# A change to a kernel

A Trainium2 kernel in raw Bass. Each change is traced through the code before it is run; then its result is given, and at the end why.

## The inputs

From the reference program:

~~~python
kernel_name = 'mk_seq_postln_d1_jaxref_r4_b829c3'
~~~

The reference program's inputs, by name, type and shape:

~~~text
L0_attn_x: float32 [8, 512, 256]
L0_attn_norm1_w: float32 [256]
L0_attn_norm1_b: float32 [256]
L0_attn_gate_w: float32 [256, 512]
L0_attn_gate_b: float32 [512]
L0_attn_state_w: float32 [256, 256]
L0_attn_state_b: float32 [256]
L0_attn_out_w: float32 [256, 256]
L0_attn_out_b: float32 [256]
L0_attn_norm2_w: float32 [256]
L0_attn_norm2_b: float32 [256]
L0_attn_mlp_w1: float32 [256, 1024]
L0_attn_mlp_b1: float32 [1024]
L0_attn_mlp_w2: float32 [1024, 256]
L0_attn_mlp_b2: float32 [256]
L0_ffn_ln_gamma: float32 [256]
L0_ffn_ln_beta: float32 [256]
L0_ffn_abel_w: float32 [256, 256]
L0_ffn_abel_b: float32 [256]
L0_ffn_moe_gate_w: float32 [256, 8]
L0_ffn_moe_gate_b: float32 [8]
L0_ffn_ew1: float32 [8, 256, 512]
L0_ffn_eb1: float32 [8, 512]
L0_ffn_ew2: float32 [8, 512, 256]
L0_ffn_eb2: float32 [8, 256]
L0_ffn_gens: float32 [3, 256, 256]
L0_ffn_gc_w: float32 [512, 1]
L0_ffn_gc_b: float32 [1]
~~~

## The kernel

This version passes the check below. Parts that the changes do not touch are left out, as marked.

~~~python
import concourse.bass as bass
from concourse import mybir
from contextlib import ExitStack
F32 = mybir.dt.float32
BF16 = mybir.dt.bfloat16
I32 = mybir.dt.int32
U32 = mybir.dt.uint32
ALU = mybir.AluOpType
ACT = mybir.ActivationFunctionType
AX = mybir.AxisListType
P = 128
BATCHES, TOKENS, D = 8, 512, 256
KC = D // P
TT = TOKENS // P
HID = 1024
HC = HID // P
EPS = 1e-5
NE, FE = 8, 512
FC = FE // P
NTILES = BATCHES * TT
SLOT = 256
ST = SLOT // P
QT = 2 * NTILES * P // SLOT + NE - 1
REGION = NTILES * P
HOME, FIRST, SECOND_W, MORE_W = D, D + 1, D + 2, D + 3
DG = D + 1
ROW = D + 8
TW = D + NE
NOWHERE = 1 << 20
def wait(eng, sem, value):
# ... lines 31 to 40 stand in the diff
    return last
GENS = 3
SQ_MAX = 20
R177 = 177.0 ** 0.5
C3 = 2.0 / 3.0
C1, C2 = C3 * (1 + R177) / 88, C3 * (1 + R177) / 352
C4 = (-271 + 29 * R177) / (315 * C3)
C5, C6 = 11 * (-1 + R177) / (1260 * C3), 11 * (-9 + R177) / (5040 * C3)
C7 = (89 - R177) / (5040 * C3 * C3)
CY2 = (857 - 58 * R177) / 630
def phase_a(nc, t, kept, scratch, added):
    (ident, gamma, beta, tef, tile_expert, tile_row, nowhere, turnmat) = [kept[n] for n in (
        "ident", "gamma", "beta", "tef", "tile_expert", "tile_row", "nowhere", "turnmat")]
    (words, w1_s, w2_s, ebias, eb1, gc_b, neg_half, eps_t) = [kept[n] for n in (
        "words", "w1_s", "w2_s", "ebias", "eb1", "gc_b", "neg_half", "eps_t")]
    ab_dram, abx_dram, zs_dram, eb_dram = scratch["abel"], scratch["abx"], scratch["zs"], scratch["eb"]
    ctx = ExitStack()
    with ctx:
        def sb(name, shape, dt=F32):
            return ctx.enter_context(nc.sbuf_tensor(name, shape, dt))
        def pb(name, shape, dt=F32):
            return ctx.enter_context(nc.psum_tensor(name, shape, dt))
        used = []
        def sem(name):
            used.append(ctx.enter_context(nc.semaphore(name)))
            return used[-1]
        taken = [0]
        def over_weights(n, dt=F32):
            at = taken[0]
            taken[0] += n
            return words[:, at:at + n].bitcast(dt) if dt != F32 else words[:, at:at + n]
        def tokens_of(x):
            return x.rearrange("p (t d) -> p t d", t=TT)
        def chunks_of(x):
            return x.rearrange("p (k n) -> p k n", k=KC)
        def split_of(x, k):
            return x.rearrange("p (s k n) -> p s k n", s=2, k=k)
        n1w, n1b = sb("n1w", [P, KC]), sb("n1b", [P, KC])
        n2w, n2b = sb("n2w", [P, KC]), sb("n2b", [P, KC])
        gate_b = sb("gate_b", [P, 2 * KC])
        state_b = sb("state_b", [P, KC])
        mlp_b1 = sb("mlp_b1", [P, HC])
        gc1_row = sb("gc1_row", [P, D])
        x1 = sb("x1", [P, TT, D])
        z2 = sb("z2", [P, TT, D])
        state_b_row = x1[:, 0]
        vectors = [(n1w, "n1w"), (n1b, "n1b"), (n2w, "n2w"), (n2b, "n2b"), (gate_b, "gate_b"),
                   (state_b, "state_b"), (mlp_b1, "mlp_b1"), (state_b_row, "state_b_row"), (gamma, "gamma"),
                   (beta, "beta"), (gc1_row, "gc1_row")]
        mean_w = sb("mean_w", [P, 2, KC, P], BF16)
        mlp_w1 = sb("mlp_w1", [P, 2, KC, HID], BF16)
        mlp_w2 = sb("mlp_w2", [P, 2, HC, D], BF16)
        z1 = tokens_of(over_weights(TT * D))
        xn = chunks_of(over_weights(KC * TOKENS))
        xn_s = split_of(over_weights(KC * TOKENS, BF16), KC)
        g, gg = [chunks_of(over_weights(KC * TOKENS)) for _ in range(2)]
        g_s, gg_s = [split_of(over_weights(KC * TOKENS, BF16), KC) for _ in range(2)]
        az, rz = [over_weights(TOKENS) for _ in range(2)]
        delta, decay = [over_weights(TOKENS) for _ in range(2)]
        u, q, y = [chunks_of(over_weights(KC * TOKENS)) for _ in range(3)]
        y_s = split_of(over_weights(KC * TOKENS, BF16), KC)
        gate_w = split_of(over_weights(KC * 2 * D, BF16), KC)
        state_w, out_w = [split_of(over_weights(KC * D, BF16), KC) for _ in range(2)]
        x_ob = tokens_of(over_weights(TT * D))
        weights = [(gate_w, "gate_w", KC, 2 * D), (state_w, "state_w", KC, D), (out_w, "out_w", KC, D),
                   (mlp_w1, "mlp_w1", KC, HID), (mlp_w2, "mlp_w2", HC, D)]
        staged = sb("staged", [P, 2, TT * DG + TT * D])
        mean_full = z2[:, 0].rearrange("p (k n) -> p k n", k=KC)
        mean_col = sb("mean_col", [P, KC])
        mean_b = sb("mean_b", [P, 1])
        tok_f = sb("tok_f", [P, KC, TW])
        tok_h = sb("tok_h", [P, KC, TW + NE], BF16)
        tok_l = sb("tok_l", [P, KC, TW], BF16)
        spare = [sb(f"raw{k}", [P, KC * FE])[:, :] for k in range(2)]
        tok_b = spare[0][0:1, 0:TW]
        tok_bl, bias2 = sb("tok_bl", [1, TW], BF16), sb("bias2", [2, TW + NE], BF16)
        tri, ones = sb("tri", [P, P], BF16), sb("ones", [P, P], BF16)
        ebase = sb("ebase", [P, NE], BF16)
        ones8 = sb("ones8", [P, NE])
        iota8i, iota8 = sb("iota8i", [P, NE], I32), sb("iota8", [P, NE])
# ... lines 121 to 129 left out
        xn2_s = sb("xn2_s", [P, 2, KC, TOKENS], BF16)
# ... lines 131 to 156 left out
        z4T_s = staged[:, 1, TT * DG:TT * DG + TT * D].bitcast(BF16).rearrange("p (k n) -> p k n", k=2 * KC)
# ... lines 158 to 178 left out
        bank = [pb(f"bank{k}", [P, 512]) for k in range(8)]
        def token_pair(k):
            return bank[k][:, :].rearrange("p (t d) -> p t d", t=2)
# ... lines 182 to 188 left out
        zT_done, xn_r, xn_head, xn_tail = [sem(n) for n in ("zT_done", "xn_r", "xn_head", "xn_tail")]
        gate_done, g_r, xg_r, g_head, g_tail, gg_head, gg_tail = [sem(n) for n in (
            "gate_done", "g_r", "xg_r", "g_head", "g_tail", "gg_head", "gg_tail")]
        zz_done, az_r, rz_r, ez_r, lz_r, delta_r, decay_r = [sem(n) for n in (
            "zz_done", "az_r", "rz_r", "ez_r", "lz_r", "delta_r", "decay_r")]
        u_done, b_done, u_r, q_r, y_r, y_head, y_tail = [sem(n) for n in (
            "u_done", "b_done", "u_r", "q_r", "y_r", "y_head", "y_tail")]
        out_done, x1_r = sem("out_done"), sem("x1_r")
# ... lines 197 to 199 left out
        z2T_done, xn2_r, xn2_head, xn2_tail = [sem(n) for n in ("z2T_done", "xn2_r", "xn2_head", "xn2_tail")]
        m_done, hf_r, h_head, h_tail, o_done, v_r = [sem(n) for n in (
            "m_done", "hf_r", "h_head", "h_tail", "o_done", "v_r")]
# ... lines 203 to 205 left out
        z4T_done, z4T_head, z4T_tail, ab_done, gelu_r, part_r, abx_r, abx_stored = [sem(n) for n in (
            "z4T_done", "z4T_head", "z4T_tail", "ab_done", "gelu_r", "part_r", "abx_r", "abx_stored")]
# ... lines 208 to 224 left out
        def fold_bank(m):
            return bank[(0, 1, 5, 4)[m % 4] if m < 4 * FC else (6, 7, 0, 1, 5, 4)[(m - 4 * FC) % 6]]
        def branch_bank(j, n):
            return bank[(2, 3, 6, 7)[n] if j == LAST else n]
        def turn_banks(j):
            return (6, 7) if j == LAST else (2, 3)
        def mat(k):
            return bank[k][:, :].rearrange("p (c d) -> p c d", c=KC)
        block = ctx.enter_context(nc.Block())
        @block.sync
        def _(sp):
# ... lines 236 to 238 left out
            def lay_biases(i, par):
                wait(sp, x1_r, 2 * i)
                sp.dma_start(x_ob[:, :, :], row4("out_b_row")).then_inc(ob_set, 16)
                wait(sp, v_r, 2 * (i - 1))
# ... lines 243 to 263 left out
            sp.dma_start(tok_f[:, :, D:TW], t["mgw"].rearrange("(k p) n -> p k n", p=P)).then_inc(tok_in, 16)
            sp.dma_start(tok_b[:, 0:D], t["abel_b"][0:1, :]).then_inc(tok_in, 16)
            sp.dma_start(tok_b[:, D:TW], t["mgb"][0:1, :]).then_inc(tok_in, 16)
# ... lines 267 to 288 left out
            for i in range(BATCHES):
# ... lines 290 to 303 left out
                if i == 0:
                    sp.wait_ge(bias_r, 3)
                    sp.dma_start(bias2[1:2, 0:TW], tok_bl[:, :]).then_inc(bias_set, 16)
# ... lines 307 to 409 left out
        def _(act):
# ... lines 411 to 420 left out
            def norm1(i):
                for c in range(KC):
                    act.wait_ge(zT_done, 2 * i + c + 1)
                    wait(act, xg_r, i)
                    wait(act, xn_tail, i)
                    nc.scalar.activation(xn[:, c], bank[6 + c if i == 0 else c][:, :], ACT.Identity,
# ... lines 427 to 444 left out
            def token_weights():
                act.wait_ge(tok_in, 64)
                for k in range(KC):
                    nc.scalar.activation(tok_h[:, k, 0:TW], tok_f[:, k], ACT.Copy, scale=gamma[:, k:k + 1])\
                        .then_inc(tok_head, 1)
            def silus(i, cs):
                for c in cs:
                    act.wait_ge(gate_done, 4 * i + c + 1)
                    wait(act, g_tail if c < KC else gg_tail, i)
                    dst = g if c < KC else gg
                    nc.scalar.activation(dst[:, c % KC], bank[c][:, :], ACT.Silu,
# ... lines 456 to 460 left out
            def norm2(j):
                for c in range(KC):
                    act.wait_ge(z2T_done, 2 * j + c + 1)
                    wait(act, xn2_tail, j)
                    nc.scalar.activation(xn2[:, c], bank[5 + c][:, :], ACT.Identity, bias=n2b[:, c:c + 1],
                                         scale=n2w[:, c:c + 1]).then_inc(xn2_r, 1)
            def magnitudes(i):
                act.wait_ge(zz_done, i + 1)
                wait(act, delta_r, i)
                nc.scalar.activation(az[:, :], bank[4][:, :], ACT.Abs, bias=mean_b[:, :]).then_inc(az_r, 1)
                nc.scalar.activation(rz[:, :], bank[4][:, :], ACT.Relu, bias=mean_b[:, :]).then_inc(rz_r, 1)
# ... lines 472 to 481 left out
            def gap_exps(j):
                act.wait_ge(gap_r, j + 1)
                at = slice(j * TT, (j + 1) * TT)
                nc.scalar.activation(td[:, at], td[:, at], ACT.Exp).then_inc(gap_exp, 1)
# ... lines 486 to 496 left out
            def gelus(j, ks):
                for k in ks:
                    act.wait_ge(m_done, HC * j + k + 1)
                    wait(act, h_tail, HC * j + k + 1 - HR)
                    nc.scalar.activation(hf[:, k % HR], bank[5 + (2 + k) % 3][:, :], ACT.Gelu,
# ... lines 502 to 504 left out
            def y_heads(i):
                for c in range(KC):
                    act.wait_ge(y_r, 2 * i + c + 1)
                    wait(act, out_done, 2 * i)
                    nc.scalar.activation(y_s[:, 0, c], y[:, c], ACT.Copy).then_inc(y_head, 1)
            def z4_heads(j):
                wait(act, ab_done, TT * j)
                for c in range(KC):
                    act.wait_ge(z4T_done, KC * j + c + 1)
                    nc.scalar.activation(z4T_s[:, c], bank[turn_banks(j)[c]][:, :], ACT.Copy).then_inc(z4T_head, 1)
            def branch_gelus(j):
# ... lines 516 to 518 left out
                for n in range(TT):
                    act.wait_ge(ab_done, TT * j + n + 1)
                    nc.scalar.activation(abel[j % 2][:, n, 0:D], branch_bank(j, n)[:, 0:D], ACT.Gelu).then_inc(gelu_r, 1)
# ... lines 522 to 567 left out
        def _(dve):
# ... lines 569 to 592 left out
            def stt(dst, x, c, z):
                return nc.vector.scalar_tensor_tensor(dst, x, c, z, ALU.mult, ALU.add)
# ... lines 595 to 600 left out
            def normalise(dst, src, mv, rs, done):
                for n in range(TT):
                    nc.vector.tensor_scalar(dst[:, n], src[:, n], mv[:, n, 0:1], rs[:, n:n + 1],
                                            ALU.subtract, ALU.mult).then_inc(done, 1)
            def split(dst, src, head, tail, b):
                nc.vector.tensor_copy(dst[:, 0], src).then_inc(head, 1)
                dve.wait_ge(head, b + 1)
                nc.vector.tensor_tensor(dst[:, 1], src, dst[:, 0], ALU.subtract).then_inc(tail, 1)
# ... lines 609 to 619 left out
            def norm1_split(i):
                dve.wait_ge(xn_r, 2 * i + 2)
                wait(dve, zz_done, i)
                split(xn_s, xn[:, :, :], xn_head, xn_tail, i)
# ... lines 624 to 701 left out
            def gate_column():
                dve.wait_ge(turnmat_r, 2)
                for k in range(KC):
                    at = turnmat[:, k, k * P:(k + 1) * P]
                    nc.vector.tensor_tensor(at, at, ident[:, :], ALU.add).then_inc(plus_one, 1)
# ... lines 707 to 712 left out
            def turned_biases():
                dve.wait_ge(eb_done, 1)
                nc.vector.tensor_copy(eb2[:, :], bank[4][0:NE, 0:DG]).then_inc(eb_r, 1)
            def w1_tails(es):
                for e in es:
                    at = slice(e * (KC * FE), (e + 1) * (KC * FE))
                    dve.wait_ge(w1_head, e + 1)
                    nc.vector.tensor_tensor(w1_s[:, 1, at], raw[e % RAW], w1_s[:, 0, at], ALU.subtract)\
                        .then_inc(w1_tail, 1)
            def w2_tails(es):
                for m in range(FC * es[0], FC * es[-1] + FC):
                    at = slice(m * DG, (m + 1) * DG)
                    dve.wait_ge(w2_head, m + 1)
                    nc.vector.tensor_tensor(w2_s[:, 1, at], fold_bank(m)[:, 0:DG], w2_s[:, 0, at], ALU.subtract)\
                        .then_inc(w2_tail, 1)
            def token_weights():
                for k in range(KC):
                    dve.wait_ge(tok_head, k + 1)
                    nc.vector.scalar_tensor_tensor(tok_l[:, k], tok_f[:, k], gamma[:, k:k + 1], tok_h[:, k, 0:TW],
                                                   ALU.mult, ALU.subtract).then_inc(tok_r, 1)
                dve.wait_ge(tok_r, KC)
                nc.vector.tensor_copy(tok_h[:, :, TW:TW + NE], tok_l[:, :, D:TW]).then_inc(tok_r, 1)
                dve.wait_ge(bias_done, 1)
                dve.wait_ge(const_r, 3)
                nc.vector.tensor_tensor(tok_b[:, :], tok_b[:, :], bank[5][0:1, 0:TW], ALU.add).then_inc(bias_r, 1)
                dve.wait_ge(bias_r, 1)
                nc.vector.tensor_copy(bias2[0:1, 0:TW], tok_b[:, :]).then_inc(bias_r, 1)
                dve.wait_ge(bias_r, 2)
                nc.vector.tensor_tensor(tok_bl[:, :], tok_b[:, :], bias2[0:1, 0:TW], ALU.subtract)\
# ... lines 742 to 747 left out
            def norm2(j):
                for h in range(2):
                    dve.wait_ge(out_done, 2 * j + h + 1)
                    dve.wait_ge(xob_r, 16 * j + 16)
                    wait(dve, xres_r, 16 * j)
                    nc.vector.tensor_tensor(x1[:, 2 * h:2 * h + 2], token_pair(2 + h), x_ob[:, 2 * h:2 * h + 2],
# ... lines 754 to 760 left out
            def norm2_split(j):
                dve.wait_ge(xn2_r, 2 * j + 2)
                wait(dve, m_done, HC * j)
                split(xn2_s, xn2[:, :, :], xn2_head, xn2_tail, j)
# ... lines 765 to 783 left out
            def scans(i, j):
                for c in range(KC):
                    dve.wait_ge(u_done, 2 * i + c + 1)
                    dve.wait_ge(delta_r, i + 1)
                    wait(dve, q_r, 2 * i)
                    nc.vector.scalar_tensor_tensor(u[:, c], bank[c][:, :], state_b[:, c:c + 1], delta[:, :],
                                                   ALU.add, ALU.mult).then_inc(u_r, 1)
                for c in range(KC):
# ... lines 792 to 794 left out
                    nc.vector.scalar_tensor_tensor(q[:, c], bank[2 + c][:, :], state_b[:, c:c + 1], u[:, c],
                                                   ALU.add, ALU.mult).then_inc(q_r, 1)
                for c in range(KC):
                    dve.wait_ge(q_r, 2 * i + c + 1)
# ... lines 799 to 804 left out
                for c in range(KC):
                    dve.wait_ge(y_head, 2 * i + c + 1)
                    nc.vector.tensor_tensor(y_s[:, 1, c], y[:, c], y_s[:, 0, c], ALU.subtract).then_inc(y_tail, 1)
            def branch_sum(j, par, h):
# ... lines 809 to 812 left out
                nc.vector.tensor_tensor(v[:, 2 * h:2 * h + 2], token_pair(6 + h), x_res[:, par, 2 * h:2 * h + 2],
                                        ALU.add).then_inc(v_r, 1)
            def norm3(j):
                dve.wait_ge(v_r, 2 * j + 2)
# ... lines 817 to 827 left out
            def z4_tails(j):
                for c in range(KC):
                    dve.wait_ge(z4T_head, KC * j + c + 1)
                    nc.vector.tensor_tensor(z4T_s[:, KC + c], bank[turn_banks(j)[c]][:, :], z4T_s[:, c], ALU.subtract)\
                        .then_inc(z4T_tail, 1)
            def logit_rows(j, beside=lambda n: None):
                for n in range(TT):
                    dve.wait_ge(gelu_r, TT * j + n + 1)
                    nc.vector.tensor_copy(logits[:, n], branch_bank(j, n)[:, D:TW]).then_inc(lg_r, 1)
                    beside(n)
                dve.wait_ge(lg_r, 2 * TT * j + TT)
                for n in range(TT):
                    nc.vector.tensor_tensor(logits[:, n], logits[:, n], branch_bank(j, n)[:, TW:TW + NE], ALU.add)\
# ... lines 841 to 874 left out
            def places(j):
                dve.wait_ge(rank_done, j + 1)
                link(nc.vector.tensor_tensor(
                    prod[:, :, :, :].rearrange("p r n e -> p r (n e)"),
                    bank[3 if j == LAST else 4][:, 0:TT * NE].rearrange("p (a m) -> p a m", a=1).to_broadcast([P, 2, TT * NE]),
# ... lines 880 to 889 left out
            def weigh(j):
                at = slice(j * TT, (j + 1) * TT)
# ... lines 892 to 894 left out
                link(nc.vector.tensor_scalar(wv[:, :], td[:, at], 1.0, None, ALU.add))
                link(nc.vector.reciprocal(wv[:, :], wv[:, :]))
                wait(dve, sent[j % 2], 16 * 2 * TT * (j // 2))
                nc.vector.tensor_tensor(tag(SECOND_W), td[:, at], wv[:, :], ALU.mult).then_inc(weight_r, 1)
# ... lines 899 to 982 left out
            gelu_tail(LAST, 0)
            gelu_tail(LAST, 1)
            w1_tails((3,))
            gelu_tail(LAST, 2)
            gelu_tail(LAST, 3)
            z4_tails(LAST - 1)
            w1_tails((4,))
            gelu_tail(LAST, 4)
            gelu_tail(LAST, 5)
            w1_tails((5,))
            gelu_tail(LAST, 6)
            gelu_tail(LAST, 7)
            logit_rows(LAST - 1)
            picked_of(LAST - 1)
            dots(LAST - 1)
            sums(LAST - 1)
            weigh(LAST - 1)
            places(LAST - 1)
            count_on(LAST - 1)
            w1_tails((6,))
            branch_sum(LAST, LAST % 2, 0)
            w1_tails((7,))
            branch_sum(LAST, LAST % 2, 1)
            norm3(LAST)
            w2_tails((0,))
            norm3_rows(LAST)
            w2_tails((1,))
            z4_tails(LAST)
            w2_tails((2,))
            logit_rows(LAST, dot_and_sum)
            picked_of(LAST)
            count_on(LAST)
            weigh(LAST)
            places(LAST)
            w2_tails((3, 4))
            def each_tile(x):
                return x.rearrange("p (a e) -> p a e", a=1).to_broadcast([P, QT, NE])
            def each_query(x):
                return x.rearrange("p (q a) -> p q a", a=1).to_broadcast([P, QT, NE])
            dve.wait_ge(cnt_done, 1)
            link(nc.vector.tensor_copy(cnt[:, :], bank[2][:, 0:NE]),
                 nc.vector.tensor_scalar(first_row[:, :], iota8[:, :], float(REGION), None, ALU.mult))
            link(nc.vector.tensor_tensor(
                over[:, :, :], cnt[:, :].rearrange("p (e a) -> p e a", a=1).to_broadcast([P, NE, 16]),
                iota16[:, :].rearrange("p (a m) -> p a m", a=1).to_broadcast([P, NE, 16]), ALU.is_gt),
                nc.vector.tensor_scalar(last_row[:, :], cnt[:, :], -float(SLOT), 0.0, ALU.add, ALU.max))
            link(nc.vector.reduce_sum(ntile[:, :], over[:, :, :], AX.X),
                 nc.vector.tensor_tensor(last_row[:, :], last_row[:, :], first_row[:, :], ALU.add))
            link(nc.vector.tensor_tensor_scan(cumt[:, :], ones8[:, :], ntile[:, :], 0.0, ALU.mult, ALU.add))
            link(nc.vector.tensor_tensor(base[:, :], cumt[:, :], ntile[:, :], ALU.subtract),
                 nc.vector.tensor_tensor(below[:, :, :], each_tile(cumt[:, :]), each_query(iotaq[:, :]), ALU.is_le))
            link(nc.vector.reduce_sum(tef[:, :], below[:, :, :], AX.X),
                 nc.vector.scalar_tensor_tensor(first_row[:, :], base[:, :], -float(SLOT), first_row[:, :],
                                                ALU.mult, ALU.add))
            link(nc.vector.tensor_scalar(tef[:, :], tef[:, :], float(NE - 1), None, ALU.min))
            w2_tails((5,))
            link(nc.vector.tensor_copy(tile_expert[:, :], tef[:, :]),
                 nc.vector.tensor_tensor(below[:, :, :], each_tile(iota8[:, :]), each_query(tef[:, :]), ALU.is_equal))
            link(nc.vector.tensor_tensor(tprod[:, 0], below[:, :, :], each_tile(first_row[:, :]), ALU.mult),
                 nc.vector.tensor_tensor(tprod[:, 1], below[:, :, :], each_tile(last_row[:, :]), ALU.mult))
            link(nc.vector.reduce_sum(rowf[:, :], tprod[:, 0], AX.X),
                 nc.vector.reduce_sum(limit[:, :], tprod[:, 1], AX.X))
            link(nc.vector.scalar_tensor_tensor(rowf[:, :], iotaq[:, :], float(SLOT), rowf[:, :], ALU.mult, ALU.add))
            link(nc.vector.tensor_tensor(tile_row[:, :], rowf[:, :], limit[:, :], ALU.min),
                 nc.vector.tensor_tensor(shift[:, :], rowf[:, :], limit[:, :], ALU.subtract))
            link(nc.vector.tensor_tensor(
                again[:, :, :], iotap[:, :].rearrange("p (a s) -> p a s", a=1).to_broadcast([P, QT, ST]),
                shift[:, :].rearrange("p (q a) -> p q a", a=1).to_broadcast([P, QT, ST]), ALU.is_lt))
            link(nc.vector.tensor_scalar(nowhere[:, :, :], again[:, :, :], float(NOWHERE), None, ALU.mult))
            w2_tails(range(6, NE))
        @block.tensor
        def _(pe):
            pe.wait_ge(ident_done, 3)
            def turn(src, banks, done):
                for c in range(KC):
                    for n in range(TT):
                        last = nc.tensor.transpose(bank[banks[c]][:, n * P:(n + 1) * P],
                                                   src[:, n, c * P:(c + 1) * P], ident[:, :])
                    last.then_inc(done, 1)
            def turn1(i):
# ... lines 1063 to 1070 stand in the diff
                    split_product(nc, bank[c][:, :], lambda s, k: gate_w[:, s, k, c * P:(c + 1) * P],
                                  lambda s, k: xn_s[:, s, k], KC).then_inc(gate_done, 1)
            def step_size(i):
                wait(pe, az_r, i)
                wait(pe, rz_r, i)
                wait(pe, pos_r, i - LAG)
                if i == 2:
                    pe.wait_ge(eb_r, 1)
                split_product(nc, bank[4][:, :], lambda s, k: mean_w[:, s, k], lambda s, k: xn_s[:, s, k], KC)\
                    .then_inc(zz_done, 1)
            def turn2(j):
                pe.wait_ge(z2_r, TT * j + TT)
                wait(pe, hf_r, HC * j)
                wait(pe, v_r, 2 * j - 1)
                if j == 0:
                    pe.wait_ge(bias_r, 1)
                turn(z2, (5, 6), z2T_done)
            def turn4(j, i):
                pe.wait_ge(z4_r, TT * j + TT)
                if i < BATCHES:
                    pe.wait_ge(g_r, 4 * i + 4)
                elif i == BATCHES:
                    pe.wait_ge(x1_r, 2 * LAST + 2)
                else:
# ... lines 1095 to 1107 stand in the diff
                wait(pe, gelu_r, TT * (i - LAG + 1))
                wait(pe, lg_r, 2 * TT * (i - LAG + 1))
                for c in range(KC):
                    split_product(nc, bank[c][:, :], lambda s, k: state_w[:, s, k, c * P:(c + 1) * P],
                                  lambda s, k: g_s[:, s, k], KC).then_inc(u_done, 1)
                pe.wait_ge(gg_tail, i + 1)
                for c in range(KC):
                    split_product(nc, bank[2 + c][:, :], lambda s, k: state_w[:, s, k, c * P:(c + 1) * P],
                                  lambda s, k: gg_s[:, s, k], KC).then_inc(b_done, 1)
            def mlp_down(j, halves):
                pe.wait_ge(h_tail, HC * j + HC)
                for h in halves:
                    for n in (2 * h, 2 * h + 1):
                        last = split_product(nc, token_pair(6 + h)[:, n % 2], lambda s, k: h_s[:, s, k, n * P:(n + 1) * P],
# ... lines 1122 to 1134 stand in the diff
                    last = nc.tensor.matmul(bank[5][0:1, 0:TW], beta[:, k:k + 1], tok_f[:, k], start=k == 0,
# ... lines 1136 to 1142 stand in the diff
                    pe.wait_ge(bias_set, 16)
                for n in range(TT):
                    at = slice(n * P, (n + 1) * P)
                    if i < BATCHES:
                        pe.wait_ge(g_r, 4 * i + n + 1)
                    elif n >= KC:
                        pe.wait_ge(x1_r, 2 * LAST + n - KC + 1)
                    if i > BATCHES:
                        pe.wait_ge(gelu_r, TT * j)
                        pe.wait_ge(lg_r, 2 * TT * j)
                    if i >= BATCHES:
                        pe.wait_ge(u_r, 2 * LAST + 2)
                    out = branch_bank(j, n)
                    nc.tensor.matmul(out[:, 0:TW + NE], ones[0:2, :], bias2[:, :], start=True, stop=False)
# ... lines 1157 to 1162 stand in the diff
            def ranks(j):
                pe.wait_ge(picked_r, j + 1)
                wait(pe, seen_r, j)
                pe.wait_ge(rz_r, min(j + LAG, LAST) + 1)
                wait(pe, pos_r, j)
                if j == 0:
                    pe.wait_ge(const_r, 4 + NE + 5)
                if j == LAST:
                    pe.wait_ge(gelu_r, TT * BATCHES)
                out = bank[3 if j == LAST else 4][:, 0:TT * NE].rearrange("p (n e) -> p n e", e=NE)
                nc.tensor.matmul(out, tri[:, :], picked[:, :, :], start=True, stop=False)
                nc.tensor.matmul(out, ones[:, :],
                                 ebase[:, :].rearrange("p (a e) -> p a e", a=1).to_broadcast([P, TT, NE]),
                                 start=False, stop=False)
                for n in range(TT - 1):
                    nc.tensor.matmul(out[:, n + 1:TT], ones[:, :], picked[:, n:n + 1, :].to_broadcast([P, TT - 1 - n, NE]),
                                     start=False, stop=False)
                nc.tensor.matmul(out, ones[:, :], seen[:, j % 2:j % 2 + 1, :].to_broadcast([P, TT, NE]),
                                 start=False, stop=True).then_inc(rank_done, 1)
            def turned_biases():
                pe.wait_ge(turn_r, KC)
                pe.wait_ge(az_r, 2)
                pe.wait_ge(rz_r, 2)
                for k in range(KC):
                    last = nc.tensor.matmul(bank[4][0:NE, 0:DG], eb2t[:, k], turnmat[:, k], start=k == 0,
                                            stop=k == KC - 1)
                last.then_inc(eb_done, 1)
            def fold(e):
                pe.wait_ge(raw_in[(NE + e) % RAW], 16 * ((NE + e) // RAW) + 16)
                w2t = raw[(NE + e) % RAW]
                for c in range(FC):
                    m = FC * e + c
                    if m < 2:
                        pe.wait_ge(gelu_r, TT * (LAST - 1) + m + 1)
                        pe.wait_ge(lg_r, 2 * TT * LAST)
                    elif m == 2:
                        pe.wait_ge(hf_r, HC * BATCHES)
                    elif m == 3:
                        pe.wait_ge(pos_r, LAST)
                    if m < 4 * FC:
                        wait(pe, w2_tail, m - 3)
                    elif m >= 4 * FC + 2:
                        pe.wait_ge(w2_tail, m - 5)
                    for k in range(KC):
                        last = nc.tensor.matmul(fold_bank(m)[:, 0:DG], w2t[:, k * FE + c * P:k * FE + (c + 1) * P],
                                                turnmat[:, k], start=k == 0, stop=k == KC - 1)
                    last.then_inc(fold_done, 1)
            def turn_mat(src, b, done):
                for m in range(KC):
                    for k in range(KC):
                        last = nc.tensor.transpose(mat(b)[:, k, m * P:(m + 1) * P], src[:, m, k * P:(k + 1) * P],
                                                   ident[:, :])
                last.then_inc(done, 1)
            def product(lhsT, rhs, b, done):
                for m in range(KC):
                    for k in range(KC):
                        last = nc.tensor.matmul(mat(b)[:, m], lhsT[:, k, m * P:(m + 1) * P], rhs[:, k],
                                                start=k == 0, stop=k == KC - 1)
                last.then_inc(done, 1)
            def exponential_round(n, lhs, rhs, paired=False):
                for s in range(GENS):
                    if isinstance(n, int) and n == 0:
                        pe.wait_ge(gens_in, 16)
                    else:
                        pe.wait_ge(mat_r, n - GENS + s + 1)
                    turn_mat(lhs[:, s], s, turned)
                for s in range(GENS):
                    pe.wait_ge(aT_r, n + s + 1)
                    if paired:
                        pe.wait_ge(rhs_r, n - GENS + s + 1)
                    product(aT[:, s], rhs[:, s], GENS + s, prod_done)
            def first_pair():
                turn_mat(X[:, 0], 6, pair_turned)
            def first_product():
                pe.wait_ge(pair_r, 1)
                product(aT[:, 0], X[:, 1], 7, pair_done)
            def second_pair():
                pe.wait_ge(turnmat_r, 1)
                turn_mat(L[:, 0], 6, pair_turned)
            def second_product():
                pe.wait_ge(pair_r, 2)
                product(aT[:, 1], X[:, 2], 7, pair_done)
            exponential_round(0, A, A)
            exponential_round(GENS, A2, U, True)
            exponential_round(2 * GENS, L, U, True)
            turn1(0)
            pe.wait_ge(sq_r, 6)
            squarings = pe.value_load(sq_i[0:1, 0:1], min_val=1, max_val=SQ_MAX)
            with pe.Fori(0, squarings) as k:
                exponential_round(k * GENS + 3 * GENS, X, X)
            pe.wait_ge(mat_r, squarings * GENS + 3 * GENS)
            for i in range(BATCHES):
# ... lines 1255 to 1261 stand in the diff
                    turn2(i - 1)
                gates(i, range(KC, 2 * KC))
                if i == 0:
                    pe.wait_ge(mean_done, 6)
                step_size(i)
                if i == 1:
                    pe.wait_ge(w_tail, len(weights))
                if i == 0:
                    first_pair()
                    token_bias()
                    first_product()
                    pe.wait_ge(w_tail, 2)
                else:
                    if j >= 0:
                        turn4(j, i)
                    mlp_up(i - 1, range(0, HC - 1))
                    if j >= 0:
                        branch(j, i)
                    mlp_up(i - 1, (HC - 1,))
                if i == 1:
                    turned_biases()
                states(i)
                if i > 0:
                    mlp_down(i - 1, (0,))
                if j >= 0:
                    ranks(j)
                if i == 0:
                    second_pair()
                if i < LAST:
                    turn1(i + 1)
                if i == 0:
                    second_product()
                    pe.wait_ge(w_tail, 3)
                project(i)
                if i > 0:
                    mlp_down(i - 1, (1,))
            turn2(LAST)
            mlp_up(LAST, range(0, 2))
            turn4(LAST - 1, BATCHES)
            mlp_up(LAST, range(2, HC))
            branch(LAST - 1, BATCHES)
            mlp_down(LAST, (0,))
            ranks(LAST - 1)
            mlp_down(LAST, (1,))
            fold(0)
            fold(1)
            turn4(LAST, BATCHES + 1)
            fold(2)
            branch(LAST, BATCHES + 1)
            fold(3)
            ranks(LAST)
            pe.wait_ge(seen_r, BATCHES)
            nc.tensor.matmul(bank[2][:, 0:NE], ones[:, :], seen[:, BATCHES % 2, :], start=True, stop=True)\
                .then_inc(cnt_done, 1)
            for e in range(4, NE):
                fold(e)
    numbers = sorted(s.num for s in used)
    nc.gpsimd.sem_clear(range(numbers[0], numbers[-1] + 1))
    nc.all_engine_barrier()
def moe(nc, t, scratch, added, out):
    keep = ExitStack()
    with keep:
        def ksb(name, shape, dt=F32):
            return keep.enter_context(nc.sbuf_tensor(name, shape, dt))
        ident = ksb("ident_b", [P, P])
        gamma, beta = ksb("gamma", [P, KC]), ksb("beta", [P, KC])
        tef = ksb("tef", [P, QT])
        tile_expert, tile_row = ksb("tile_expert", [P, QT], I32), ksb("tile_row", [P, QT], I32)
        nowhere = ksb("nowhere", [P, QT, ST])
        turnmat = ksb("turnmat", [P, KC, DG])
        words = ksb("words", [P, BATCHES * 2 * TT * DG])
        rows_of_experts = words[:, :].rearrange("p (b r t d) -> p b r t d", b=BATCHES, r=2, t=TT)
        W1 = NE * KC * FE
        w1_s = words[:, 0:W1].bitcast(BF16).rearrange("p (s n) -> p s n", s=2)
        w2_s = words[:, W1:W1 + NE * FC * DG].bitcast(BF16).rearrange("p (s n) -> p s n", s=2)
        ebias = ksb("ebias", [P, NE * DG])
        eb1 = ksb("eb1", [P, NE * FC])
        gc_b = ksb("gc_b", [P, 1])
        neg_half = ksb("neg_half", [P, 2 * TT])
        eps_t = ksb("eps_t", [P, TT])
# ... lines 1342 to 1345 left out
def experts(nc, kept, scratch, out):
# ... lines 1347 to 1353 left out
    with ctx:
# ... lines 1355 to 1366 left out
        is_first, more, at = sb("is_first", [P, 4, ST]), sb("more", [P, 4, ST]), sb("at_e", [P, 4, ST])
        weight = sb("weight", [P, 4, ST])
# ... lines 1369 to 1372 left out
        up_bank = [[pb(f"up{i}{j}", [P, 2, SLOT]) for j in range(2)] for i in range(2)]
# ... lines 1374 to 1386 left out
        total, less_mean = sb("total", [P, 2, TT]), sb("less_mean", [P, 2, TT])
# ... lines 1388 to 1401 left out
        def over_tiles(eng, body, first=0, last=QT, every_four=lambda q: None):
# ... lines 1403 to 1408 left out
            for q in range(TAIL, last):
# ... lines 1410 to 1460 left out
        def _(act):
# ... lines 1462 to 1470 left out
            def gelus(q, k):
                par = k % 2
                e = act.value_load(tile_expert[0:1, bass.ds(q, 1)], min_val=0, max_val=NE - 1)
                for c in range(FC):
# ... lines 1475 to 1477 left out
                    nc.scalar.activation(hf[:, par, c], up_bank[par][c // 2][:, c % 2], ACT.Gelu,
                                         bias=eb1[:, bass.ds(e * FC + c, 1)]).then_inc(hf_r, 1)
            def results(q, k):
                par = k % 2
                act.wait_ge(weight_r, q + 1)
                if not (isinstance(q, int) and q < 2):
                    before = (k - 2) % 4
                    act.wait_ge(ys_out[before], (q - 2 - before) * 4 * ST + 16 * ST)
                for n in range(ST):
                    act.wait_ge(yb_r, ST * q + n + 1)
                    nc.scalar.activation(ye[:, par, n], yb[:, par, n], ACT.Copy,
                                         scale=weight[:, k, n:n + 1]).then_inc(ye_r, 1)
# ... lines 1490 to 1526 left out
        def _(dve):
            def places(q, k):
# ... lines 1529 to 1537 left out
                nc.vector.scalar_tensor_tensor(at[:, k], is_first[:, k], -float(NTILES * P), tag(HOME, I32), ALU.mult,
                                               ALU.add).then_inc(at_r, 1)
                dve.wait_ge(more_r, q + 1)
                nc.vector.tensor_tensor(weight[:, k], more[:, k], tag(SECOND_W, F32), ALU.add)\
                    .then_inc(weight_r, 1)
                dve.wait_ge(at_r, q + 1)
                nc.vector.scalar_tensor_tensor(place[:, k], at[:, k], float(NTILES * P),
# ... lines 1545 to 1584 left out
            def mixed(b):
# ... lines 1586 to 1588 left out
                for n in range(TT):
                    nc.vector.scalar_tensor_tensor(mix[:, b % MIX, n], diff[:, b % 2, n, 0:D], gate[:, b, n:n + 1],
                                                   abx[:, b, n], ALU.mult, ALU.add,
                                                   accum_out=total[:, par, n:n + 1]).then_inc(mix_r, 1)
# ... lines 1593 to 1595 left out
                nc.vector.tensor_scalar(less_mean[:, par], total[:, par], -1.0 / D, None, ALU.mult).then_inc(mean_r, 1)
# ... lines 1597 to 1620 left out
        def _(pe):
            def turned_rows(q, k):
                pe.wait_ge(zs_in[k], (q - k) * 4 + 16)
                wait(pe, xe_r, KC * (q - 1))
                for s in range(ST):
                    for c in range(KC):
                        last = nc.tensor.transpose(turn_bank[k % 2][:, c, s * P:(s + 1) * P],
                                                   xr[:, k, s, c * P:(c + 1) * P], ident[:, :])
                last.then_inc(xT_done, 1)
            def up(q, r, e):
                par = r % 2
                pe.wait_ge(xe_tail, q + 1)
                for c in range(FC):
                    if c % 2 == 0:
                        wait(pe, hf_r, FC * (q - 2) + c + 2)
                    last = split_product(nc, up_bank[par][c // 2][:, c % 2],
                                         lambda s, k: w1_s[:, s, bass.ds(e * (KC * FE) + (k * FE + c * P), P)],
                                         lambda s, k: xe_s[:, par, s * KC + k], KC)
                    if c % 2:
                        last.then_inc(up_done, 1)
            def down(q, r, e):
                par = r % 2
                pe.wait_ge(h_tail, 2 * q + 2)
                for n in range(ST):
                    wait(pe, yb_r, ST * (q - 1) + n + 1)
                    last = split_product(nc, down_bank[n][:, 0:DG],
                                         lambda s, k: h_s[:, par, s, k, n * P:(n + 1) * P],
                                         lambda s, k: w2_s[:, s, bass.ds(e * (FC * DG) + k * DG, DG)], FC)
                last.then_inc(down_done, 1)
# ... lines 1650 to 1665 left out
def kernel(**inputs):
# ... lines 1667 to 1676 left out
    laid = {
# ... lines 1678 to 1682 left out
        "gate_w": a[L + "gate_w"], "state_w": a[L + "state_w"], "out_w": a[L + "out_w"],
        "mlp_w1": a[L + "mlp_w1"], "mlp_w2": a[L + "mlp_w2"],
# ... lines 1685 to 1706 left out
~~~

## The check

Each version is built for the chip and then run in the instruction-level simulator with its race detector on. The run must end, and the outputs must be finite and agree with the reference within bounds. A version can fail by a data race, a semaphore race, a deadlock, NaN or inf, wrong values, a read of memory that it has not written, or a refusal by the build. The simulator fills memory that was never written with NaN and refuses most reads of bytes that still belong to an earlier tile. The race detector takes semaphore waits and drains, with what follows from them, as order. Queue order serves between TensorE's matmuls and transposes, except in the row-tile case below; on another engine it does not order a compute instruction's write after an earlier compute instruction's read, whatever the distance. It also counts as data races, when nothing orders them, two engines on one PSUM bank and 32-partition quadrant, reads included; two matmuls from different row tiles of one tiling mode into one bank and quadrant; and two Pool instructions in which different Q7 cores both read or both write the same 16 partitions, the cores being counted from each operand's start partition. A wait on an engine's compute instruction covers its earlier compute instructions. Most reads of SBUF or PSUM bytes last written under another tensor's name are refused, padding included.

## Change 1, to the kernel above

~~~diff
--- before.py
+++ after.py
@@ -31,10 +31,12 @@
     if not isinstance(value, int) or value > 0:
         eng.wait_ge(sem, value)
 def split_product(nc, dst, lhs, rhs, terms, start=True, stop=True):
+    return part_product(nc, dst, lhs, rhs, terms, ((0, 0), (0, 1), (1, 0)), start, stop)
+def part_product(nc, dst, lhs, rhs, terms, parts, start, stop):
     n, last = 0, None
-    total = 3 * terms
+    total = len(parts) * terms
     for k in range(terms):
-        for a, b in ((0, 0), (0, 1), (1, 0)):
+        for a, b in parts:
             last = nc.tensor.matmul(dst, lhs(a, k), rhs(b, k), start=start and n == 0,
                                     stop=stop and n == total - 1)
             n += 1
@@ -1063,8 +1065,19 @@
                 pe.wait_ge(z1_r, TT * i + TT)
                 wait(pe, u_r, 2 * i)
                 turn(z1, (6, 7) if i == 0 else (0, 1), zT_done)
+            def first_gates(i):
+                def weight(c):
+                    return lambda s, k: gate_w[:, s, k, c * P:(c + 1) * P]
+                def rows_of_step(s, k):
+                    return xn_s[:, s, k]
+                pe.wait_ge(xn_head, i + 1)
+                for c in range(KC):
+                    part_product(nc, bank[c][:, :], weight(c), rows_of_step, KC, ((0, 0), (1, 0)), True, False)
+                pe.wait_ge(xn_tail, i + 1)
+                for c in range(KC):
+                    part_product(nc, bank[c][:, :], weight(c), rows_of_step, KC, ((0, 1),), False, True)\
+                        .then_inc(gate_done, 1)
             def gates(i, cs):
-                pe.wait_ge(xn_tail, i + 1)
                 for c in cs:
                     if c >= KC:
                         wait(pe, x1_r, 2 * (i - 1) + c - KC + 1)
@@ -1095,13 +1108,27 @@
                     pe.wait_ge(v_r, 2 * BATCHES)
                 turn(rows[:, j % 2], turn_banks(j), z4T_done)
             def mlp_up(j, ms):
-                pe.wait_ge(xn2_tail, j + 1)
-                wait(pe, v_r, 2 * j)
+                def up_bank(m):
+                    return bank[5 + (2 + m) % 3][:, :]
+                def weight(m):
+                    return lambda s, k: mlp_w1[:, s, k, m * P:(m + 1) * P]
+                def rows_of_step(s, k):
+                    return xn2_s[:, s, k]
+                if 0 in ms:
+                    pe.wait_ge(xn2_head, j + 1)
+                    wait(pe, v_r, 2 * j)
+                    for m in range(2):
+                        part_product(nc, up_bank(m), weight(m), rows_of_step, KC, ((0, 0), (1, 0)), True, False)
+                    pe.wait_ge(xn2_tail, j + 1)
+                    for m in range(2):
+                        part_product(nc, up_bank(m), weight(m), rows_of_step, KC, ((0, 1),), False, True)\
+                            .then_inc(m_done, 1)
                 for m in ms:
+                    if m < 2:
+                        continue
                     if m >= 3:
                         pe.wait_ge(hf_r, HC * j + m - 2)
-                    split_product(nc, bank[5 + (2 + m) % 3][:, :], lambda s, k: mlp_w1[:, s, k, m * P:(m + 1) * P],
-                                  lambda s, k: xn2_s[:, s, k], KC).then_inc(m_done, 1)
+                    split_product(nc, up_bank(m), weight(m), rows_of_step, KC).then_inc(m_done, 1)
             def states(i):
                 pe.wait_ge(g_tail, i + 1)
                 pe.wait_ge(g_r, 4 * i + 4)
@@ -1122,13 +1149,18 @@
                                              lambda s, k: mlp_w2[:, s, k], HC)
                     last.then_inc(o_done, 1)
             def project(i):
+                def weight(s, k):
+                    return out_w[:, s, k]
+                def tokens(n):
+                    return lambda s, k: y_s[:, s, k, n * P:(n + 1) * P]
+                pe.wait_ge(y_head, 2 * i + 2)
+                pe.wait_ge(q_r, 2 * i + 2)
+                for h in range(2):
+                    part_product(nc, token_pair(2 + h)[:, 0], tokens(2 * h), weight, KC, ((0, 0), (0, 1)), True, False)
                 pe.wait_ge(y_tail, 2 * i + 2)
                 for h in range(2):
-                    pe.wait_ge(q_r, 2 * i + h + 1)
-                    for n in (2 * h, 2 * h + 1):
-                        last = split_product(nc, token_pair(2 + h)[:, n % 2], lambda s, k: y_s[:, s, k, n * P:(n + 1) * P],
-                                             lambda s, k: out_w[:, s, k], KC)
-                    last.then_inc(out_done, 1)
+                    part_product(nc, token_pair(2 + h)[:, 0], tokens(2 * h), weight, KC, ((1, 0),), False, True)
+                    split_product(nc, token_pair(2 + h)[:, 1], tokens(2 * h + 1), weight, KC).then_inc(out_done, 1)
             def token_bias():
                 pe.wait_ge(tok_in, 64)
                 for k in range(KC):
@@ -1136,7 +1168,7 @@
                                             stop=k == KC - 1)
                 last.then_inc(bias_done, 1)
             def branch(j, i):
-                pe.wait_ge(z4T_tail, KC * (j + 1))
+                pe.wait_ge(z4T_head, KC * (j + 1))
                 if j == 0:
                     pe.wait_ge(tok_r, KC + 1)
                     pe.wait_ge(bias_r, 2)
@@ -1157,6 +1189,11 @@
                     for k in range(KC):
                         nc.tensor.matmul(out[:, 0:TW], z4T_s[:, k, at], tok_h[:, k, 0:TW], start=False, stop=False)
                         nc.tensor.matmul(out[:, 0:TW], z4T_s[:, k, at], tok_l[:, k], start=False, stop=False)
+                pe.wait_ge(z4T_tail, KC * (j + 1))
+                for n in range(TT):
+                    at = slice(n * P, (n + 1) * P)
+                    out = branch_bank(j, n)
+                    for k in range(KC):
                         last = nc.tensor.matmul(out[:, 0:TW + NE], z4T_s[:, KC + k, at], tok_h[:, k],
                                                 start=False, stop=k == KC - 1)
                     last.then_inc(ab_done, 1)
@@ -1255,7 +1292,7 @@
                 j = i - LAG
                 if i == 0:
                     pe.wait_ge(w_tail, 1)
-                gates(i, range(0, KC))
+                first_gates(i)
                 if i == 1:
                     pe.wait_ge(turnmat_r, 2)
                 if i > 0:
~~~

### Trace

1. The hunks in order.
- `split_product` now calls `part_product`, which takes a list of (lhs half, rhs half) pairs.
- New `first_gates(i)`: banks 0 and 1, `gate_w`, `xn_s`, waits on `xn_head` and `xn_tail`, increments `gate_done`. `gates` loses its `xn_tail` wait.
- `mlp_up`: m = 0, 1 are split around `xn2_head` and `xn2_tail`; banks `5 + (2 + m) % 3`, `m_done`, `v_r`.
- `project`: split around `y_head` and `y_tail`; banks 2 and 3, `q_r`, `out_done`.
- `branch`: opens on `z4T_head`; the tail matmuls move behind `z4T_tail`; `branch_bank`, `ab_done`.
- The main loop calls `first_gates(i)` instead of `gates(i, range(0, KC))`.

2. `part_product`. With three parts and KC = 2, total = 6, start at n = 0 and stop at n = 5, so `split_product` emits the same matmuls. With two parts and `True, False`, only n = 0 carries start and none carries stop. With one part and `False, True`, none carries start and n = 1 carries stop. All operands stay bf16 slices in SBUF with fp32 PSUM outputs of at most 512 columns. No allocation is added.

3. `first_gates` reads. The first loop uses (0,0) and (1,0), so rhs is `xn_s[:, 0, k]` only. `split` writes it with `tensor_copy(dst[:, 0], src).then_inc(head, 1)`, once per batch: `xn_head` is 1 at i = 0 and 8 at i = 7, matching `i + 1`. The vector engine meanwhile writes `dst[:, 1]`, different bytes, and only reads `dst[:, 0]`. The (0,1) part follows `pe.wait_ge(xn_tail, i + 1)`. `gate_w` halves are behind `pe.wait_ge(w_tail, 1)`, which stands before the call.

4. Are banks 0 and 1 free this early? For i > 0 `norm1` reads them on ScalarE and increments `xn_r`. `norm1_split` has `dve.wait_ge(xn_r, 2 * i + 2)` before the head copy, so `xn_head` covers both reads. The head copy is one vector instruction before the tail, and the only wait between them is on `head` itself, so only the tail instruction drops out of the order, and it touches no PSUM. Each group has its own bank, so start on bank 1 leaves bank 0's bits alone. `gate_done` still goes 4i+1, 4i+2 for c = 0, 1. `gates(i, range(KC, 2 * KC))` and `step_size` sit behind the `xn_tail` wait in PE program order, which replaces the removed wait.

5. `mlp_up` banks and counts. m = 0 gives bank 7, m = 1 bank 5, m = 2 bank 6, m = 3 bank 7. Calls: `range(0, 7)` then `(7,)`; for LAST, `range(0, 2)` then `range(2, 8)`. `0 in ms` holds once per j, and both such ranges contain m = 1. `m_done` rises in order m = 0..7, to 8j + m + 1, as `gelus` expects. The calls without 0 lose the `xn2_tail` and `v_r` waits, but the earlier call of the same j has passed both with the same values.

6. Are banks 7 and 5 free at `xn2_head`? ScalarE `norm2` reads `bank[5 + c]`; `norm2_split` has `dve.wait_ge(xn2_r, 2 * j + 2)` before the head copy. Bank 7 is read by `branch_sum` through `token_pair(6 + h)`; `wait(pe, v_r, 2 * j)` is kept ahead of the first matmul. The previous Gelu reads of bank 7 are behind `wait(pe, hf_r, HC * j)` in `turn2`. Between the two halves of the groups the PE issues nothing else, so no start clears banks 7 or 5.

7. `project` reads. lhs is `tokens(n)`, rhs is `weight`. Parts (0,0), (0,1) read `y_s[:, 0, k]` and both halves of `out_w`. `y_heads` increments `y_head` once per c, so `2 * i + 2` (2 at i = 0, 16 at i = 7) covers both chunks. Part (1,0) reads `y_s[:, 1, k]`, behind `pe.wait_ge(y_tail, 2 * i + 2)`. Banks 2 and 3 are read by the `q` instructions; `pe.wait_ge(q_r, 2 * i + 2)` covers both, and `q_r` reaches that value before the tails are issued, so no cycle forms.

8. Two groups share a bank in `project`: does a start clear an open group? The Trainium skill, "PSUM — Partial Sum Buffer", states that a starting matmul clears the written-bits of the whole 2 KiB bank on its quadrants, so an open group would then be overwritten. Bank 2: token tile 0, columns 0:256, starts; bank 3: tile 2 starts; then tile 0's (1,0) part accumulates in bank 2 with bits still set and stops; only then `split_product` into `token_pair(2)[:, 1]`, columns 256:512, starts. It clears bits, not data, and tile 0 is finished. Bank 3 runs the same way for h = 1. The same page states that matmuls start and complete in program order, so `out_done` on the last matmul of each h covers both tiles of the bank; the count stays 2i + h + 1.

9. `branch` reads. The first loop reads `z4T_s[:, k, at]`, written by `z4_heads` with `z4T_head` at 2j + c + 1; the wait is `KC * (j + 1)`. The second loop reads `z4T_s[:, KC + k, at]` behind `z4T_tail`. Each n has its own bank, so four open groups do not clear one another. The bias matmul starts columns 0:272 and the tail accumulates on 0:272. `ab_done` still rises once per n in order.

10. What else did the `z4T_tail` wait order? `z4_tails(j)` reads `bank[turn_banks(j)[c]]` on VectorE: `tensor_tensor(z4T_s[:, KC + c], bank[turn_banks(j)[c]][:, :], ...)`. For j = 0 and any j < LAST, `turn_banks` is (2, 3) and `branch_bank(j, n)` is bank n. So n = 2 and n = 3 write banks 2 and 3 with `matmul(out[:, 0:TW + NE], ones[0:2, :], bias2[:, :], start=True)`, over all 128 partitions. For j = LAST, `turn_banks` is (6, 7) and `branch_bank` gives (2, 3, 6, 7): again n = 2, 3 hit the banks being read.

11. Does another wait order those writes after the vector reads? `z4T_head` is ScalarE's increment and precedes the tails. `g_r` at `4 * i + n + 1` was already met to 4i + 4 in `turn4`. The `hf_r` waits in `mlp_up` count ScalarE's Gelus; `gelus` waits on `h_tail` at `HC * j + k + 1 - HR`, which could reach past `z4_tails` only by vector program order. HR and the middle-batch vector order are left out.

12. The last batch is printed. PE: `turn4(LAST, 9)`, `fold(2)`, `branch(LAST, 9)`. `fold(2)` has m = 8..11 and waits `w2_tail` up to m − 3 = 8. VectorE issues `w2_tails((0,))`, `norm3_rows`, `w2_tails((1,))`, which brings `w2_tail` to 8, and then `z4_tails(LAST)`. So that wait stops just short of the tails. The waits in `branch`: `x1_r` 15 and 16, `gelu_r` 28, `lg_r` 56, `u_r` 16. `lg_r` 56 comes from `logit_rows(LAST - 1)`; `x1_r` 16 was already awaited in `turn4(LAST - 1, BATCHES)`; `u_r` 16 precedes `project(7)`; `gelu_r` 28 comes from ScalarE for batch 6. None follows `z4_tails(LAST)`. The matmuls into banks 6 and 7 are unordered against the vector reads of those banks, same columns 0:272 and same quadrants.

13. Weighing. Steps 2 to 9 close: counts match, no cycle appears, no open group is cleared. The one fault is the write of `branch` for n = 2, 3 into the banks that `z4_tails` still reads. It may show first at j = 0 on banks 2 and 3, depending on lines left out; at j = LAST on banks 6 and 7 the printed lines give no order on any schedule. Wrong tails would be only a consequence. The forecast is a data race.

Verdict before the run: it fails with a data race (chance of passing: 3 in 100).

### Result

The version failed with a data race.

~~~text
PsumBankConflict: PSUM bank conflict (core 0): DVE READ(bank2) and the earlier PE WRITE(bank2) both use PSUM bank 2, partitions 0-31, and nothing orders them: the earlier instruction is PE instruction #623 and engine DVE is only synchronized with PE instructions through #590.
Prior Instruction I-4287 :  PE Matmult out=[dt.float32@bank2_set:[[512, 128], [1, 264]]] in=[dt.bfloat16@tok_l_set+264:[[528, 128], [1, 264]], dt.bfloat16@staged_set+6928:[[8208, 128], [1, 128]]] start_tensor_calc=False stop_tensor_calc=False tile_size=(128, 128) tile_position=(0, 0) 
Current Instruction I-2067 : DVE TensorTensor wait:S[z4T_head]>=1 out=[dt.bfloat16@staged_set+7184:[[8208, 128], [1, 512]]] in=[dt.float32@bank2_set:[[512, 128], [1, 512]], dt.bfloat16@staged_set+6160:[[8208, 128], [1, 512]]] op=AluOpType.subtract  update:S[z4T_tail]++1
~~~

## Trying a fix

Step 10 found it. `z4T_head` >= 1 gives j = 0, c = 0; `staged_set+6928` with `tok_l_set+264` gives n = 2, k = 1, on `bank2_set`. A repair needs `z4T_tail` ahead of each writer of a turn bank: n = 2 after c = 0, n = 3 after c = 1.

~~~diff
--- before.py
+++ after.py
@@ -1186,4 +1186,6 @@
                         pe.wait_ge(u_r, 2 * LAST + 2)
                     out = branch_bank(j, n)
+                    if n >= KC:
+                        pe.wait_ge(z4T_tail, KC * j + n - KC + 1)
                     nc.tensor.matmul(out[:, 0:TW + NE], ones[0:2, :], bias2[:, :], start=True, stop=False)
                     for k in range(KC):
~~~

The new waits are 2j + 1 before n = 2 and 2j + 2 before n = 3, matching the tail that reads each bank, for turn banks (2, 3) and for (6, 7) at `LAST`. The unchanged kernel awaited 2j + 2 before all of `branch`, so no new cycle forms. Banks of n = 0, 1 stay on `z4T_head`; their earlier readers are behind `lg_r`, `gelu_r`, `g_r` and `u_r`. A second fault in left-out lines is the remaining risk. Chance of passing: 90 in 100.

The patched version passed the check.

The run confirms that the wait closes the conflict on bank 2 and that no second fault shows, for j = `LAST` too; the patched version was not run on a chip. It is a cure with narrow order: n = 2 waits for the first tail and n = 3 for the second. It gives up the overlap of the head matmuls of n = 2, 3 with the tail that reads their bank; n = 0, 1 keep their early start.

## Why change 1 failed

The deciding rule comes from the check and from the Trainium skill, "PSUM — Partial Sum Buffer": two engines on one bank and 32-partition quadrant need an order. Before the change, the opening `z4T_tail` wait of `branch` gave it, for both turn banks at once.

A chip could be harmed (not run): by that page an overlap raises `PSUM_COLLISION` and mostly gives readers wrong data, and by the code a late read takes branch sums for transposes.

The trace in hindsight. Step 10 decided it, by setting `turn_banks` against `branch_bank` and asking what else the `z4T_tail` wait ordered.

Step 11 left j < LAST open because HR and the middle-batch vector order are left out; the message settles it for j = 0. Step 12's case, banks 6 and 7 at j = LAST, recounts correctly (`w2_tail` 8, `x1_r` 15 and 16, `gelu_r` 28, `lg_r` 56, `u_r` 16), but the failing run reported an earlier batch; the patched version's waits cover both.

Step 3 (`w_tail` 1 covering `gate_w`) and step 12's source of `lg_r` 56 rested on left-out increments. The parts of the change examined in steps 2 to 8 stand unaltered in the patched version, and so does step 9's split of `branch` into two loops.

To carry over. When a wait is moved later, check every access that it ordered, not only the operand that it guards. Here the tail instruction also reads a PSUM bank that the early matmuls write; any accesses of two engines to one bank and 32-partition quadrant, reads included, need an order. Evaluate the bank-choosing functions for ordinary and last batches.
